# A change to a kernel

A Trainium2 kernel in Tile for eight cores. Each change is traced through the code before it is run; then its result is given, and at the end why.

## The inputs

From the reference program:

~~~python
kernel_name = 'mk_adj_resnorm_d1_adj_r2_c4870f'
_drawn_inputs = setup_float32
def setup_float32(seed: int=0):
    np.random.seed(seed)
    _w = jnp.asarray
    def _rec_inputs():
        import jax
        import jax.numpy as jnp
        _gk = jax.random.key(0)
        x = -0.001547 + 1.001 * jax.random.normal(jax.random.fold_in(_gk, 1), (1354, 64), jnp.float32)
        _w = (1.0 + jnp.arange(1354, dtype=jnp.float32)) ** (-0.5)
        _w = _w / _w.mean()
        _pij = jnp.clip(0.0118168 * _w[:, None] * _w[None, :], 0.0, 1.0)
        _a = jax.random.uniform(jax.random.fold_in(_gk, 2), (1354, 1354)) < _pij
        _a = jnp.logical_or(_a, jnp.eye(1354, dtype=bool))
        _af = _a.astype(jnp.float32)
        _af = _af * jax.random.uniform(jax.random.fold_in(_gk, 3), (1354, 1354), jnp.float32, 0.05, 1)
        adj = _af
        return (x, adj)
    x, adj = _rec_inputs()
    def _L0_gnn_setup():
        import jax, jax.numpy as jnp
        import numpy as np
        def _laplacian(A):
            d = jnp.sum(A, axis=-1)
            dinv = 1.0 / jnp.sqrt(d)
            return A * dinv[:, None] * dinv[None, :]
        def _poly(A, theta):
            t = jax.nn.sigmoid(theta)
            N = A.shape[-1]
            P = jnp.eye(N, dtype=A.dtype)
            seg = P
            for i in range(theta.shape[0]):
                seg = seg @ A
                P = P + seg * t[i]
            return P
        key = jax.random.key(0)
        k1, k2, k3, k4 = jax.random.split(key, 4)
        N, DIN, DOUT, K_CHEB = (2048, 64, 64, 2)
        return {'x': jax.random.normal(k1, (N, DIN), dtype=jnp.float32), 'A': jax.random.uniform(k2, (N, N), dtype=jnp.float32), 'theta': jax.random.normal(k3, (K_CHEB,), dtype=jnp.float32), 'W': jax.random.normal(k4, (DOUT, DIN), dtype=jnp.float32) / np.float32(np.sqrt(DIN)), 'b': jnp.zeros((DOUT,), dtype=jnp.float32), 'k': 4}
    _L0_gnn_all = _L0_gnn_setup()
    _L0_gnn_in = {k: v for k, v in _L0_gnn_all.items() if k in ('theta', 'W', 'b')}
    del _L0_gnn_all
    return {'x': x, 'adj': adj, 'L0_gnn_theta': _L0_gnn_in['theta'], 'L0_gnn_W': _L0_gnn_in['W'], 'L0_gnn_b': _L0_gnn_in['b']}
def setup_float32(seed=0):
    import zlib
    import numpy as np
    out = dict(_drawn_inputs(seed))
    spreads = {'L0_gnn_b': (0.0, 0.1)}
    factors = {'L0_gnn_theta': 64.0}
    for name, (base, spread) in spreads.items():
        noise = np.random.default_rng([zlib.crc32(name.encode()), seed]).standard_normal(out[name].shape)
        drawn = base * np.exp(spread * noise) if base else spread * noise
        out[name] = jnp.asarray(drawn.astype(out[name].dtype))
    for name, factor in factors.items():
        out[name] = (out[name] * factor).astype(out[name].dtype)
    return out
def setup_inputs():
    return {k: jnp.asarray(v).astype(jnp.bfloat16) for k, v in setup_float32(0).items()}
~~~

## The kernel

This version passes the check below.

~~~python
import numpy as np
import concourse.bass as bass
from concourse import mybir
BF = mybir.dt.bfloat16
F32 = mybir.dt.float32
ALU = mybir.AluOpType
ACTF = mybir.ActivationFunctionType
ET = mybir.EngineType
N = 1354
R = 176
NT = 11
NB = 11
HB = (80, 96)
HO = (0, 80)
def region(b, h):
    c, o = (b // 2, b % 2) if b < 6 else ((3, 0), (4, 0), (3, 1), (5, 0), (4, 1))[b - 6]
    return c, o * R + HO[h]
def col(t):
    return 2 * t if t < 5 else 2 * (t - 5) + 1
CH = [(0, 256), (256, 512), (512, 768), (768, 1024), (1024, 1280), (1280, N)]
def input_shard_spec():
    return {}
def kernel(tc, ins, outs):
    nc = tc.nc
    x, A, theta, W, bias, out = (
        ins["x"], ins["adj"], ins["L0_gnn_theta"], ins["L0_gnn_W"], ins["L0_gnn_b"], outs[0],
    )
    G8 = [list(range(8))]
    sync = mybir.DependencyInfo(mybir.DependencyClass.Sync, mybir.DependencyReason.DATA)
    tab = np.zeros((8, 128, 16), np.float32)
    for r in range(8):
        for m in range(16):
            tab[r, 16 * r + m, m] = 1.0
    tabd = nc.inline_tensor(tab.reshape(1024, 16), name="rank_rows")
    pid = nc.sync.partition_id()
    apid = nc.scalar.partition_id()
    with tc.sbuf_pool(name="sb", bufs=1) as sb, tc.psum_pool(name="ps", bufs=2) as pp, tc.psum_pool(name="pT", bufs=1) as pT:
        def ps(shape, dt=F32):
            return pp.tile(shape, dt, tag="ps", name="ps")
        def st(shape, dt, name):
            return sb.tile(shape, dt, name=name)
        Aa = st([128, NT, N], BF, "Aa")
        own = st([96, 2, 8 * R], BF, "own")
        ATf = st([128, NT * R + 32], BF, "ATf")
        Lf = st([128, NT * R + 32], BF, "Lf")
        AT = ATf[:, 0:NT * R].rearrange("p (t r) -> p t r", r=R)
        L = Lf[:, 0:NT * R].rearrange("p (t r) -> p t r", r=R)
        E = st([128, 16], F32, "E")
        Ed = st([128, 12, 16], F32, "Ed")
        junk = st([96, 2, N], BF, "junk")
        ident = st([128, 128], BF, "ident")
        idf = st([128, 128], F32, "idf")
        zz = st([128, 2 * R], BF, "zz")
        xj = st([128, 10, 64], BF, "xj")
        xl = st([74, 64], BF, "xl")
        xT = st([64, NB, 128], BF, "xT")
        cen = st([64, 64], BF, "cen")
        xW = st([128, NB, 64], BF, "xW")
        Wt = st([64, 64], BF, "Wt")
        WT = st([64, 64], BF, "WT")
        xo = st([96, 2, 64], BF, "xo")
        bb = st([96, 64], BF, "bb")
        xb = st([96, 2, 64], F32, "xb")
        xbm = st([96, 2], F32, "xbm")
        th = st([128, 2], BF, "th")
        tt = st([128, 2], F32, "tt")
        eps = st([96, 1], F32, "eps")
        warm = st([96, 1], F32, "warm")
        sg = [st([128, 2 * R], BF, f"sg{i}") for i in range(3)]
        Gh = [st([128, 2 * R + 32], BF, f"Gh{i}") for i in range(3)]
        xWh = st([128, 6, 64], BF, "xWh")
        xbc = st([96, 2, 64], F32, "xbc")
        sco = st([96, 2], F32, "sco")
        epb = st([96, 2], F32, "epb")
        W6 = (2 * R, 2 * R, 2 * R, 2 * R, 2 * R, R)
        Gt = [st([128, W6[i]], F32, f"G{i}") for i in range(6)]
        St = [st([128, W6[i] + 32], BF, f"S{i}") for i in range(6)]
        dk = st([128, 12], F32, "dk")
        sel = st([36, 12], BF, "sel")
        lk = st([128, 12], F32, "lk")
        rd = st([128, 12], F32, "rd")
        u0 = st([128, 12, 1], BF, "u0")
        yk = st([128, 12], F32, "yk")
        u1 = st([128, 12, 2], BF, "u1")
        yo = st([96, 2], F32, "yo")
        wo = st([96, 2], F32, "wo")
        res = st([96, 2, 64], BF, "res")
        every = st([88, 16, 64], BF, "every")
        dp = st([96, 2, 2], F32, "dp")
        dsum = st([96, 2], F32, "dsum")
        sdo = st([96, 2], F32, "sdo")
        sto = st([96, 2], F32, "sto")
        yt = st([96, 2], F32, "yt")
        co = st([96, 2], F32, "co")
        cj = st([128, 12], F32, "cj")
        e = st([128, 12], F32, "e")
        ic3 = st([128, 3, 12], BF, "ic3")
        icS = st([36, 128], BF, "icS")
        icT = st([36, 12, 128], BF, "icT")
        t8 = st([96, 2, 8], F32, "t8")
        top = st([96, 2, 15, 8], F32, "top")
        TT = st([128, 2, 3, 8, 32], F32, "TT")
        cand = st([128, 2, 3, 3, 8], F32, "cand")
        with tc.collective(replica_groups=G8, shared_outs=[dk[:], yk[:], cj[:], every[:]], sems=5) as cc, \
                tc.manual_schedule(engines={ET.PE, ET.Activation, ET.DVE, ET.SP, ET.Pool}):
            s_d, s_y, s_w, s_o, s_p = cc.sems
            nc.vector.memset(eps[:], 1e-5)
            nc.scalar.dma_start(out=th[:], in_=theta[:].partition_broadcast(128))
            nc.scalar.activation(warm[:], eps[:], ACTF.Sigmoid)
            def own_rows(dst, src, eng, pid, eng1, r1):
                v = src[0:1280, :].rearrange("(b m) j -> b m j", m=128)
                ra = nc.s_assert_within(pid * 16 + 1280 - ((pid + 3) >> 3) * 48, 0, 1344,
                                        skip_runtime_bounds_check_because="16 * rank + 1280, 48 less from rank 5 on")
                rb = nc.s_assert_within((pid & 3) * 16 + 1290, 0, 1348,
                                        skip_runtime_bounds_check_because="16 * (rank mod 4) + 1290")
                eng.dma_start(out=dst[0:80, 0], in_=v[0:5, bass.ds(pid * 16, 16), :])
                eng1.dma_start(out=dst[0:80, 1], in_=v[5:10, bass.ds(r1 * 16, 16), :])
                eng.dma_start(out=dst[80:90, 1], in_=src[bass.ds(ra, 10), :])
                eng.dma_start(out=dst[90:96, 1], in_=src[bass.ds(rb, 6), :])
            def load_rows(i, t0=0, t1=10, after=None):
                c0, c1 = CH[i]
                d = nc.sync.dma_start(out=Aa[:, t0:t1, c0:c1],
                                      in_=A[128 * t0:128 * t1, c0:c1].rearrange("(t p) j -> p t j", p=128))
                if after is not None:
                    tc.add_manual_dep(d.ins, after.ins.name, sync,
                                      reason="exchanges go ahead of the rows in the DMA queue")
            def load_last(i, after=None):
                c0, c1 = CH[i]
                d = nc.sync.dma_start(out=Aa[0:74, 10, c0:c1], in_=A[1280:N, c0:c1])
                if after is not None:
                    tc.add_manual_dep(d.ins, after.ins.name, sync,
                                      reason="exchanges go ahead of the rows in the DMA queue")
            own_rows(own[:, :, 0:N], A, nc.sync, pid, nc.scalar, apid)
            nc.sync.dma_start(out=xj[:], in_=x[0:1280, :].rearrange("(p b) f -> p b f", b=10))
            load_rows(0, 0, 7)
            nc.sync.dma_start(out=E[:], in_=tabd[bass.ds(pid * 128, 128), :])
            nc.gpsimd.memset(ident[:], 0.0)
            nc.gpsimd.affine_select(out=ident[:], in_=ident[:], compare_op=ALU.not_equal, fill=1.0, base=0,
                                    pattern=[[-1, 128]], channel_multiplier=1)
            nc.gpsimd.dma_start(out=xl[:], in_=x[1280:N, :])
            nc.gpsimd.dma_start(out=Wt[:], in_=W[:, :])
            nc.gpsimd.memset(cen[:], -1.0 / 64)
            nc.gpsimd.affine_select(out=cen[:], in_=cen[:], compare_op=ALU.not_equal, fill=1.0 - 1.0 / 64, base=0,
                                    pattern=[[-1, 64]], channel_multiplier=1)
            nc.gpsimd.memset(sel[:], 0.0)
            for z in range(3):
                nc.gpsimd.affine_select(out=sel[:], in_=sel[:], compare_op=ALU.not_equal, fill=1.0, base=-12 * z,
                                        pattern=[[-1, 12]], channel_multiplier=1)
            nc.vector.memset(zz[:], 0.0)
            nc.vector.memset(own[:, :, N:8 * R], 0.0)
            nc.vector.memset(Gt[4][:], 0.0)
            nc.vector.memset(Gt[5][:], 0.0)
            for i in range(6):
                nc.vector.memset(St[i][:, W6[i]:], 0.0)
            for i in range(3):
                nc.vector.memset(Gh[i][:, 2 * R:], 0.0)
            nc.vector.memset(xo[:], 0.0)
            nc.vector.memset(dp[:], 0.5)
            nc.vector.memset(ATf[:, NT * R:], 0.0)
            nc.vector.memset(Lf[:, NT * R:], 0.0)
            nc.vector.memset(top[:], 0.0)
            nc.vector.memset(t8[:], 0.0)
            nc.vector.tensor_copy(idf[:], ident[:])
            nc.scalar.activation(tt[:], th[:], ACTF.Sigmoid)
            nc.scalar.activation(warm[:], eps[:], ACTF.Abs_reciprocal_sqrt)
            Tf = [pT.tile([128, 512], F32, tag=f"T{i}", name="T") for i in range(6)]
            Tb = [v[:, 0:2 * R] for v in Tf]
            def pair(v):
                return v.rearrange("p (o r) -> p o r", r=R)
            def t_zero(c):
                nc.tensor.matmul(Tb[c][:], zz[:, 0:128], zz[:], start=True, stop=False, skip_group_check=True)
            for c in (0, 1, 2, 3, 4, 5, 0, 1, 2, 3, 4):
                t_zero(c)
            nc.gpsimd.dma_start(out=bb[:], in_=bias[:].partition_broadcast(96))
            gpid = nc.gpsimd.partition_id()
            def own_sum(h, k):
                m = HB[h]
                i = nc.vector.tensor_scalar(junk[0:m, h, 0:k], own[0:m, h, 0:k], 1.0, 0.0, ALU.mult, ALU.add,
                                            accum_out=dp[0:m, h, 0:1])
                nc.scalar.activation(junk[0:m, h, k:N], own[0:m, h, k:N], ACTF.Copy, accum_out=dp[0:m, h, 1:2])
                return i
            def own_t(h, pa, ts):
                m = HB[h]
                return [nc.tensor.transpose(pa[:, k, 0:m], own[0:m, h, 128 * t:128 * t + 128], ident[0:m, 0:m])
                        for k, t in enumerate(ts)]
            v0, v2, v3 = (Tb[c][:].bitcast(BF) for c in (0, 2, 3))
            pa0 = v3[:, 0:640].rearrange("p (t m) -> p t m", m=80)
            pa3 = v0[:, 0:240].rearrange("p (t m) -> p t m", m=80)
            pa2 = v0[:, 240:336].unsqueeze(1)
            px1 = v2[0:64, 0:256].rearrange("p (b n) -> p b n", n=128)
            pxl = v2[0:64, 256:330]
            own_sum(0, 900)
            own_t(0, pa0, range(8))
            own_t(0, pa3, range(8, 11))
            di = own_sum(1, 900)
            nc.vector.tensor_tensor(dsum[:], dp[:, :, 0], dp[:, :, 1], ALU.add)
            own_pat = "R (b s) f -> S (R s) (b f)"
            inc = cc.remote_dma_broadcast_einops(dk[:], dsum[:], remote_sem=s_d, repeat=own_pat, sizes={"s": 16, "b": 6})
            cc.wait_inc(s_d, inc, acquire=[dk[:]])
            pa1 = ps([128, 10, 96], BF)
            oi = own_t(1, pa1, range(10))
            own_t(1, pa2, [10])
            nc.vector.tensor_copy(AT[:, 8:, 0:80], pa3)
            nc.vector.tensor_copy(AT[:, 10, 80:R], pa2[:, 0, :])
            nc.vector.tensor_copy(AT[:, 0:8, 0:80], pa0)
            nc.scalar.copy(AT[:, 5:10, 80:R], pa1[:, 5:10])
            nc.vector.tensor_copy(AT[:, 0:5, 80:R], pa1[:, 0:5])
            load_rows(0, 7, 10, oi[4])
            load_last(0)
            load_rows(1, 0, 5)
            xTv = xT[:, 0:10, :].rearrange("d b p -> d (b p)").rearrange("d (p b) -> d b p", b=10)
            px0 = ps([64, 8, 128], BF)
            for b in range(8, 10):
                nc.tensor.transpose(px1[:, b - 8, :], xj[:, b, :], ident[:])
            nc.tensor.transpose(pxl, xl[:], ident[0:74, 0:74])
            nc.scalar.copy(xTv[:, 8:10], px1)
            nc.scalar.copy(xT[:, 10, 0:74], pxl)
            for b in range(8):
                nc.tensor.transpose(px0[:, b, :], xj[:, b, :], ident[:])
            t_zero(3)
            t_zero(2)
            def t_init(c):
                o, i = ((pair(Tb[c][:]), AT[:, 2 * c:2 * c + 2, :]) if c < 3 else
                        (pair(Tb[c][:]), AT[:, 6:9:2, :] if c == 3 else AT[:, 7:11:3, :]) if c < 5 else
                        (Tb[5][:, 0:R], AT[:, 9, :]))
                nc.scalar.activation(o, i, ACTF.Copy, scale=tt[:, 0:1])
            def t_diag(*bs):
                c, o = region(bs[0], 0)
                o += 16 * bs[0]
                k = col(bs[0])
                if len(bs) == 1:
                    v, d = Tb[c][:, o:o + 16], Ed[:, k, :]
                else:
                    v = Tf[c][:, o:o + 384].rearrange("p (o w) -> p o w", w=192)[:, :, 0:16]
                    d = Ed[:, k:col(bs[1]) + 1:col(bs[1]) - k, :]
                nc.vector.tensor_tensor(v, v, d, ALU.add)
            nc.scalar.activation(u0[:, :, 0], dk[:], ACTF.Abs_reciprocal_sqrt)
            nc.scalar.activation(sdo[:], dsum[:], ACTF.Abs_reciprocal_sqrt)
            nc.vector.reciprocal(rd[:], dk[:])
            nc.scalar.activation(lk[:], rd[:], ACTF.Copy, scale=tt[:, 1:2])
            def scale_rows(eng, t):
                k = slice(col(t), col(t) + 1)
                if eng is nc.scalar:
                    nc.scalar.activation(L[:, t, :], AT[:, t, :], ACTF.Copy, scale=lk[:, k])
                elif eng is nc.gpsimd:
                    eng.tensor_scalar(L[:, t, :], AT[:, t, :], lk[:, k], None, ALU.mult)
                elif t < 2:
                    return eng.tensor_scalar(L[:, t, :], AT[:, t, :], rd[:, k], tt[:, 1:2], ALU.mult, ALU.mult)
                else:
                    return eng.tensor_scalar(L[:, t, :], AT[:, t, :], lk[:, k], None, ALU.mult)
            li = [scale_rows(nc.vector, t) for t in (0, 1, 2, 3, 4, 6, 10)]
            scale_rows(nc.gpsimd, 9)
            scale_rows(nc.scalar, 5)
            def matvec(pv, m, v):
                for h in range(2):
                    for t in range(NT):
                        o = t * R + HO[h]
                        nc.tensor.matmul(pv[:, h], m[:, o:o + 128], v[:, col(t)],
                                         start=False, stop=(t == NT - 1), skip_group_check=True)
            py = Tb[5][:, R:R + 2].unsqueeze(2)
            matvec(py, ATf, u0)
            nc.scalar.copy(yo[:].unsqueeze(2), py[0:96])
            scale_rows(nc.scalar, 8)
            scale_rows(nc.scalar, 7)
            inc = cc.remote_dma_broadcast_einops(yk[:], yo[:], remote_sem=s_y, repeat=own_pat, sizes={"s": 16, "b": 6})
            cc.wait_inc(s_y, inc, acquire=[yk[:]])
            nc.gpsimd.tensor_tensor(Ed[:], E[:].unsqueeze(1).to_broadcast([128, 12, 16]),
                                    dk[:].unsqueeze(2).to_broadcast([128, 12, 16]), ALU.mult)
            nc.vector.tensor_copy(u1[:, :, 0], yk[:])
            nc.vector.tensor_tensor(u1[:, :, 1], yk[:], u1[:, :, 0], ALU.subtract)
            nc.vector.tensor_tensor(sdo[:], sdo[:], dsum[:], ALU.mult)
            nc.vector.tensor_scalar(sto[:], sdo[:], tt[0:96, 0:1], None, ALU.mult)
            for h in range(2):
                nc.vector.scalar_tensor_tensor(yt[:, h:h + 1], yo[:, h:h + 1], sto[:, h:h + 1], dsum[:, h:h + 1], ALU.mult, ALU.add)
            load_rows(1, 5, 10, li[0])
            load_last(1)
            load_rows(2, 0, 5)
            load_rows(2, 5, 10)
            load_last(2)
            def block(b, ts=range(NT), h=None):
                n = 128 if b < 10 else 74
                c, o = region(b, h or 0)
                i0, i1 = (0, R) if h is None else (HO[h], HO[h] + HB[h])
                for t in ts:
                    k = 128 if t < 10 else 74
                    nc.tensor.matmul(Tb[c][0:n, o:o + i1 - i0], Aa[0:k, t, 128 * b:128 * b + n], L[0:k, t, i0:i1],
                                     start=(b == 0 and t == 0), stop=(t == NT - 1), skip_group_check=True)
            block(0, (0,))
            pw = ps([64, 64])
            nc.tensor.matmul(pw[:], Wt[:], cen[:], start=True, stop=True, skip_group_check=True)
            nc.scalar.copy(WT[:], pw[:])
            block(0, (1, 5, 2, 3, 9, 4, 8, 6, 10, 7))
            t_init(1)
            nc.scalar.copy(xTv[:, 0:8], px0[:])
            t_init(2)
            block(1, range(4))
            pz = Tb[5][:, R + 8:R + 12].rearrange("p (h z) -> p h z", z=2)
            matvec(pz, Lf, u1)
            block(1, range(4, NT))
            t_diag(2, 3)
            nc.vector.tensor_reduce(wo[:], pz[0:96], mybir.AxisListType.X, ALU.add)
            for h in range(2):
                wi = nc.vector.scalar_tensor_tensor(wo[:, h:h + 1], wo[:, h:h + 1], sdo[:, h:h + 1], yt[:, h:h + 1],
                                               ALU.mult, ALU.add)
            ci = nc.scalar.activation(co[:], wo[:], ACTF.Abs_reciprocal_sqrt)
            inc = cc.remote_dma_broadcast_einops(cj[:], co[:], remote_sem=s_w, repeat=own_pat, sizes={"s": 16, "b": 6})
            own_rows(xo, x, nc.gpsimd, gpid, nc.gpsimd, gpid)
            cc.wait_inc(s_w, inc, acquire=[cj[:]])
            load_rows(3, 0, 5, wi)
            load_rows(3, 5, 10)
            load_last(3)
            load_rows(4, 0, 5)
            load_rows(4, 5, 10)
            load_last(4)
            load_rows(5)
            load_last(5)
            t_init(3)
            t_init(4)
            t_diag(4)
            t_diag(5)
            nc.vector.scalar_tensor_tensor(pair(Tb[0][:]), AT[:, 0:2, :], tt[:, 0:1], pair(Tb[0][:]), ALU.mult, ALU.add)
            t_diag(0, 1)
            block(2)
            block(3)
            nc.vector.reciprocal(e[:], cj[:])
            nc.vector.tensor_scalar(e[:], e[:], -0.5, None, ALU.mult)
            nc.vector.tensor_copy(ic3[:, 0], e[:])
            nc.vector.tensor_copy(ic3[:, 2], e[:])
            nc.vector.tensor_tensor(ic3[:, 1], e[:], ic3[:, 0], ALU.subtract)
            t_init(5)
            for b in (6, 7, 8, 10, 9):
                t_diag(b)
            def xw(g):
                bs = range(0, 6) if g == 0 else range(6, NB)
                px = ps([128, 6, 64], F32)
                for b in bs:
                    n = 128 if b < 10 else 74
                    nc.tensor.matmul(px[0:n, b - bs[0], :], xT[:, b, 0:n], WT[:], start=True, stop=True,
                                     skip_group_check=True)
                if g == 0:
                    nc.scalar.activation(xWh[:], px[:], ACTF.Copy, scale=0.5)
                else:
                    nc.scalar.copy(xW[:, 6:10, :], px[:, 0:4])
                    nc.scalar.copy(xW[0:74, 10, :], px[0:74, 4])
            def icvec():
                pi = ps([36, 128], BF)
                nc.tensor.transpose(pi[:], ic3[:].rearrange("p z c -> p (z c)"), ident[:])
                nc.scalar.copy(icS[:], pi[:])
            def evac(b, h=None):
                c, o = region(b, h or 0)
                n = 128 if b < 10 else 74
                w = R if h is None else HB[h]
                nc.scalar.activation(Gt[c][0:n, o:o + w], Tb[c][0:n, o:o + w], ACTF.Copy, scale=cj[0:n, col(b):col(b) + 1])
            F, Z = 1, 0
            def to_rows(dst, b, h):
                c, o = region(b, h)
                n = 128 if b < 10 else 74
                nc.tensor.transpose(dst, Gt[c][0:n, o:o + HB[h]], idf[0:n, 0:n])
            def squares(c):
                for h in range(2):
                    nc.vector.transpose(TT[:, h, :, 2 * c:2 * c + 2, :].rearrange("p c k b -> p k c b"),
                                        pair(Gt[c][:])[:, :, HO[h]:HO[h] + 96].rearrange("p k (c b) -> p k c b", b=32))
            def square(b, hs=(1, 0)):
                for h in hs:
                    c, o = region(b, h)
                    nc.vector.transpose(TT[:, h, :, b, :], Gt[c][:, o:o + 96].rearrange("p (c b) -> p c b", b=32))
            def square_max(p, hs=(1, 0), ks=range(3)):
                k0, k1 = ((0, 4), (4, 6), (6, 8))[p]
                for k in ks:
                    for h in hs:
                        nc.vector.max(cand[:, h, k, p, :], TT[:, h, k, k0:k1, :].rearrange("p k b -> p (k b)"))
            def gather_max():
                P, V, C = nc.gpsimd.tensor_copy, nc.vector.tensor_copy, nc.scalar.copy
                for k, cps in enumerate(((P, P, P, P), (C, C, P, P), (V, V, V, C))):
                    for q in range(4):
                        cps[q](top[32 * k:32 * k + 32, :, 3 * q:3 * q + 3, :], cand[32 * q:32 * q + 32, :, k])
            def centre_own(part):
                p = nc.gpsimd
                if part == 0:
                    p.tensor_tensor(sco[:], wo[:], co[:], ALU.mult)
                    p.tensor_scalar(epb[:], wo[:], 1e-5, None, ALU.mult)
                elif part == 1:
                    p.tensor_tensor(xb[:], xo[:], bb[:].unsqueeze(1).to_broadcast([96, 2, 64]), ALU.add)
                else:
                    p.tensor_scalar(xbm[:], xbm[:], 1.0 / 64, None, ALU.mult)
                    p.tensor_tensor(xb[:], xb[:], xbm[:].unsqueeze(2).to_broadcast([96, 2, 64]), ALU.subtract)
                    p.tensor_tensor(xbc[:], xb[:], sco[:].unsqueeze(2).to_broadcast([96, 2, 64]), ALU.mult)
            def keep_warm(k):
                for c in range(k):
                    nc.tensor.matmul(Tb[c % 4][:], zz[:, 0:128], zz[:], start=False, stop=False, skip_group_check=True)
            def icmask(k0, k1):
                nc.gpsimd.tensor_tensor(icT[:, k0:k1], icS[:].unsqueeze(1).to_broadcast([36, k1 - k0, 128]),
                                        sel[:, k0:k1].unsqueeze(2).to_broadcast([36, k1 - k0, 128]), ALU.mult)
            for b in range(4):
                evac(b)
            block(4)
            xw(0)
            squares(0)
            squares(1)
            square_max(0)
            nc.scalar.copy(Gh[0][:, 0:2 * R], Gt[0][:])
            nc.scalar.copy(Gh[1][:, 0:2 * R], Gt[1][:])
            block(5)
            evac(4)
            evac(5)
            icvec()
            xw(1)
            centre_own(0)
            icmask(0, 9)
            centre_own(1)
            squares(2)
            square_max(1)
            block(6)
            evac(6)
            nc.scalar.copy(Gh[2][:, 0:2 * R], Gt[2][:])
            square(6)
            block(7)
            evac(7)
            square(7)
            square_max(2)
            pr = [None, None]
            def aggregate(b, src, xs, h, last, first=False):
                n = 128 if b < 10 else 74
                c, o = region(b, h)
                m = 128 if h == 0 or src is Gh else HB[h]
                nc.tensor.matmul(pr[h][0:m, :], src[c][0:n, o:o + m], xs[0:n, b, :],
                                 start=first, stop=last, skip_group_check=True)
            def early(h):
                m = HB[h]
                for b in range(6):
                    aggregate(b, Gh, xWh, h, False, b == 0)
            def pm_rows(h):
                n = 128
                c, o = region(8, h)
                v = Tf[h][0:HB[h], 2 * R:2 * R + 128]
                nc.tensor.matmul(v, Gt[c][0:n, o:o + HB[h]], idf[:], start=False, stop=True, is_transpose=True,
                                 skip_group_check=True)
                return v
            def top_last(h):
                nc.vector.max(top[0:HB[h], h, 12, :], pm[h])
            def top_rows(h):
                nc.vector.max(top[0:HB[h], h, 13, :], pn[h][0:HB[h], :])
            def top_final(h):
                nc.vector.max(t8[0:HB[h], h, :], top[0:HB[h], h].rearrange("p c e -> p (c e)"))
            pm, pn = [None, None], [None, None]
            block(8, h=F)
            evac(8, F)
            block(9, h=F)
            evac(9, F)
            block(10, range(0, 3), h=F)
            pm[F] = pm_rows(F)
            top_last(F)
            block(10, range(3, NT), h=F)
            evac(10, F)
            gather_max()
            icmask(9, 12)
            pn[F] = ps([96, 202])
            block(8, range(0, 5), h=Z)
            to_rows(pn[F][0:HB[F], 0:128], 9, F)
            block(8, range(5, NT), h=Z)
            evac(8, Z)
            to_rows(pn[F][0:HB[F], 128:202], 10, F)
            nc.vector.tensor_reduce(xbm[:], xb[:], mybir.AxisListType.X, ALU.add)
            centre_own(2)
            top_rows(F)
            top_final(F)
            block(9, h=Z)
            evac(9, Z)
            pm[Z] = pm_rows(Z)
            th3 = st([96, 2, 36], BF, "th3")
            thT = st([36, R], BF, "thT")
            pt = [None, None]
            sq = st([96, 2, 64], F32, "sq")
            vs = st([96, 2], F32, "vs")
            rs = st([96, 2], F32, "rs")
            def threshold(h, between=None):
                m = HB[h]
                nc.vector.tensor_tensor(th3[0:m, h, 0:24], t8[0:m, h, 3:4].to_broadcast([m, 24]),
                                        t8[0:m, h, 4:5].to_broadcast([m, 24]), ALU.add)
                if between is not None:
                    between()
                nc.vector.scalar_tensor_tensor(th3[0:m, h, 24:36], t8[0:m, h, 3:4].to_broadcast([m, 12]), t8[0:m, h, 4:5],
                                               th3[0:m, h, 0:12], ALU.add, ALU.subtract)
            def threshold_row(h):
                pt[h] = Tf[2][0:36, 2 * R:2 * R + HB[h]] if h == F else prz[0:36, 64:64 + HB[h]]
                nc.tensor.matmul(pt[h], th3[0:HB[h], h, :], ident[0:HB[h], 0:HB[h]], start=False, stop=True,
                                 skip_group_check=True)
            def threshold_copy(h):
                nc.scalar.copy(thT[:, HO[h]:HO[h] + HB[h]], pt[h][:, 0:HB[h]])
            def compare(h, bs):
                for b in bs:
                    c, o = region(b, h)
                    n = 128 if b < 10 else 74
                    nc.tensor.matmul(Tb[c][0:n, o:o + HB[h]], icT[:, col(b), 0:n], thT[:, HO[h]:HO[h] + HB[h]],
                                     start=False, stop=True, skip_group_check=True)
            def half(v, c, h):
                if c < 5:
                    return pair(v[c][:, 0:2 * R])[:, :, HO[h]:HO[h] + HB[h]]
                return v[c][:, HO[h]:HO[h] + HB[h]]
            def direct(c, h):
                nc.vector.scalar_tensor_tensor(half(St, c, h), half(Tb, c, h), 0.0, half(Gt, c, h), ALU.is_ge, ALU.mult)
            def sign(c, h):
                nc.scalar.activation(half(sg, c, h), half(Tb, c, h), ACTF.Sign)
            def signed(eng, c, h):
                eng.tensor_tensor(half(St, c, h), half(sg, c, h), half(Gh, c, h), ALU.mult)
            def own_part(h):
                m = HB[h]
                nc.tensor.matmul(pr[h], idf[0:m, :], xbc[0:m, h, :], start=False, stop=False, skip_group_check=True)
            def late(h, bs, last=True):
                for b in bs:
                    aggregate(b, St, xWh if b < 6 else xW, h, last and b == bs[-1])
            def normalise(h):
                m = HB[h]
                nc.scalar.activation(sq[0:m, h, :], pr[h][0:m], ACTF.Square, accum_out=vs[0:m, h:h + 1])
                nc.scalar.activation(rs[0:m, h:h + 1], vs[0:m, h:h + 1], ACTF.Abs_reciprocal_sqrt, bias=epb[0:m, h:h + 1],
                                     scale=1.0 / 64)
                if h == F:
                    nc.vector.tensor_scalar(res[0:m, h, :], pr[h][0:m], rs[0:m, h:h + 1], None, ALU.mult)
                else:
                    nc.scalar.activation(res[0:m, h, :], pr[h][0:m], ACTF.Copy, scale=rs[0:m, h:h + 1])
            block(10, h=Z)
            evac(10, Z)
            def spare_rows(b, c):
                n = 128 if b < 10 else 74
                g, o = region(b, Z)
                v = Tf[c][0:HB[Z], 2 * R:2 * R + n]
                nc.tensor.matmul(v, Gt[g][0:n, o:o + HB[Z]], idf[0:n, 0:n], start=False, stop=True, is_transpose=True,
                                 skip_group_check=True)
                nc.vector.max(top[0:HB[Z], Z, b + 4, :], v)
            threshold(F, lambda: top_last(Z))
            spare_rows(9, 5)
            pr[F] = ps([128, 64])
            early(F)
            threshold_row(F)
            threshold_copy(F)
            spare_rows(10, 4)
            top_final(Z)
            prz = ps([128, 144])
            pr[Z] = prz[:, 0:64]
            early(Z)
            compare(F, (6, 8, 0, 1, 2, 3, 9, 4, 5, 7, 10))
            sign(0, F)
            signed(nc.gpsimd, 0, F)
            sign(1, F)
            signed(nc.gpsimd, 1, F)
            sign(2, F)
            own_part(F)
            threshold(Z)
            direct(3, F)
            threshold_row(Z)
            threshold_copy(Z)
            direct(5, F)
            direct(4, F)
            signed(nc.vector, 2, F)
            late(F, (6, 8, 9), False)
            compare(Z, (6, 8, 0, 1, 7, 10, 2, 3, 9, 4, 5))
            own_part(Z)
            sign(0, Z)
            signed(nc.gpsimd, 0, Z)
            direct(3, Z)
            sign(1, Z)
            sign(2, Z)
            direct(4, Z)
            direct(5, Z)
            signed(nc.vector, 1, Z)
            signed(nc.vector, 2, Z)
            late(F, (7, 10, 4, 5, 0, 1, 2, 3))
            normalise(F)
            late(Z, (6, 8, 7, 10, 9, 0, 1, 2, 3, 4, 5))
            normalise(Z)
            incs = [None, None]
            for h in (F, Z):
                m = HB[h]
                incs[h] = cc.remote_dma_broadcast_einops(every[40 * h:40 * h + m // 2], res[0:m, h, :], remote_sem=(s_o, s_p)[h],
                                                         repeat="R (b s) f -> S (b R) s f", sizes={"s": 16, "b": m // 16})
            ov = out[0:1344, :].rearrange("(p r) f -> p (r f)", r=16)
            ev = every[:].rearrange("p s f -> p (s f)")
            cc.wait_inc(s_p, incs[1], acquire=[every[40:88]])
            nc.sync.dma_start(out=ov[40:84], in_=ev[40:84])
            nc.gpsimd.dma_start(out=out[1344:N, :].rearrange("r f -> (r f)").unsqueeze(0), in_=ev[84:85, 0:640])
            cc.wait_inc(s_o, incs[0], acquire=[every[0:40]])
            nc.sync.dma_start(out=ov[0:40], in_=ev[0:40])
~~~

## The check

Each version is built for the chip and then run in the instruction-level simulator with its race detector on. The run must end, and the outputs must be finite and agree with the reference within bounds. A version can fail by a data race, a semaphore race, a deadlock, NaN or inf, wrong values, a read of memory that it has not written, or a refusal by the build. The simulator fills memory that was never written with NaN and refuses most reads of bytes that still belong to an earlier tile. Tile gives a tile its slot at its first write; tiles of one tag take their slots in the order in which the code first writes them, while other ready work may be reordered; a deadlock over slots is found when the kernel is built.

## Change 1, to the kernel above

~~~diff
--- before.py
+++ after.py
@@ -7,16 +7,16 @@
 ACTF = mybir.ActivationFunctionType
 ET = mybir.EngineType
 N = 1354
-R = 176
+R = 170
 NT = 11
 NB = 11
-HB = (80, 96)
+HB = (80, 90)
 HO = (0, 80)
 def region(b, h):
     c, o = (b // 2, b % 2) if b < 6 else ((3, 0), (4, 0), (3, 1), (5, 0), (4, 1))[b - 6]
     return c, o * R + HO[h]
 def col(t):
-    return 2 * t if t < 5 else 2 * (t - 5) + 1
+    return 10 if t == 10 else 2 * t if t < 5 else 2 * (t - 5) + 1
 CH = [(0, 256), (256, 512), (512, 768), (768, 1024), (1024, 1280), (1280, N)]
 def input_shard_spec():
     return {}
@@ -27,11 +27,14 @@
     )
     G8 = [list(range(8))]
     sync = mybir.DependencyInfo(mybir.DependencyClass.Sync, mybir.DependencyReason.DATA)
-    tab = np.zeros((8, 128, 16), np.float32)
+    tab = np.zeros((8, 128, 26), np.float32)
     for r in range(8):
         for m in range(16):
             tab[r, 16 * r + m, m] = 1.0
-    tabd = nc.inline_tensor(tab.reshape(1024, 16), name="rank_rows")
+        for m in range(min(10, 74 - 10 * r)):
+            tab[r, 10 * r + m, 16 + m] = 1.0
+    tabd = nc.inline_tensor(tab.reshape(1024, 26), name="rank_rows")
+    oned = nc.inline_tensor(np.ones((48, 1), np.float32), name="ones")
     pid = nc.sync.partition_id()
     apid = nc.scalar.partition_id()
     with tc.sbuf_pool(name="sb", bufs=1) as sb, tc.psum_pool(name="ps", bufs=2) as pp, tc.psum_pool(name="pT", bufs=1) as pT:
@@ -40,13 +43,13 @@
         def st(shape, dt, name):
             return sb.tile(shape, dt, name=name)
         Aa = st([128, NT, N], BF, "Aa")
-        own = st([96, 2, 8 * R], BF, "own")
-        ATf = st([128, NT * R + 32], BF, "ATf")
-        Lf = st([128, NT * R + 32], BF, "Lf")
+        own = st([96, 2, 128 * NT], BF, "own")
+        ATf = st([128, NT * R + 48], BF, "ATf")
+        Lf = st([128, NT * R + 48], BF, "Lf")
         AT = ATf[:, 0:NT * R].rearrange("p (t r) -> p t r", r=R)
         L = Lf[:, 0:NT * R].rearrange("p (t r) -> p t r", r=R)
-        E = st([128, 16], F32, "E")
-        Ed = st([128, 12, 16], F32, "Ed")
+        E = st([128, 26], F32, "E")
+        Ed = st([128, 11, 16], F32, "Ed")
         junk = st([96, 2, N], BF, "junk")
         ident = st([128, 128], BF, "ident")
         idf = st([128, 128], F32, "idf")
@@ -67,41 +70,42 @@
         eps = st([96, 1], F32, "eps")
         warm = st([96, 1], F32, "warm")
         sg = [st([128, 2 * R], BF, f"sg{i}") for i in range(3)]
-        Gh = [st([128, 2 * R + 32], BF, f"Gh{i}") for i in range(3)]
+        Gh = [st([128, 2 * R + 48], BF, f"Gh{i}") for i in range(3)]
         xWh = st([128, 6, 64], BF, "xWh")
         xbc = st([96, 2, 64], F32, "xbc")
         sco = st([96, 2], F32, "sco")
         epb = st([96, 2], F32, "epb")
         W6 = (2 * R, 2 * R, 2 * R, 2 * R, 2 * R, R)
-        Gt = [st([128, W6[i]], F32, f"G{i}") for i in range(6)]
-        St = [st([128, W6[i] + 32], BF, f"S{i}") for i in range(6)]
-        dk = st([128, 12], F32, "dk")
-        sel = st([36, 12], BF, "sel")
-        lk = st([128, 12], F32, "lk")
-        rd = st([128, 12], F32, "rd")
-        u0 = st([128, 12, 1], BF, "u0")
-        yk = st([128, 12], F32, "yk")
-        u1 = st([128, 12, 2], BF, "u1")
+        Gt = [st([128, W6[i] + 80], F32, f"G{i}") for i in range(6)]
+        St = [st([128, W6[i] + 48], BF, f"S{i}") for i in range(6)]
+        dk = st([128, 11], F32, "dk")
+        sel = st([33, 11], BF, "sel")
+        lk = st([128, 11], F32, "lk")
+        rd = st([128, 11], F32, "rd")
+        u0 = st([128, 11, 1], BF, "u0")
+        yk = st([128, 11], F32, "yk")
+        u1 = st([128, 11, 2], BF, "u1")
         yo = st([96, 2], F32, "yo")
         wo = st([96, 2], F32, "wo")
         res = st([96, 2, 64], BF, "res")
-        every = st([88, 16, 64], BF, "every")
+        every = st([80, 16, 64], BF, "every")
+        every10 = st([8, 10, 64], BF, "every10")
         dp = st([96, 2, 2], F32, "dp")
         dsum = st([96, 2], F32, "dsum")
         sdo = st([96, 2], F32, "sdo")
         sto = st([96, 2], F32, "sto")
         yt = st([96, 2], F32, "yt")
         co = st([96, 2], F32, "co")
-        cj = st([128, 12], F32, "cj")
-        e = st([128, 12], F32, "e")
-        ic3 = st([128, 3, 12], BF, "ic3")
-        icS = st([36, 128], BF, "icS")
-        icT = st([36, 12, 128], BF, "icT")
+        cj = st([128, 11], F32, "cj")
+        e = st([128, 11], F32, "e")
+        ic3 = st([128, 3, 11], BF, "ic3")
+        icS = st([33, 128], BF, "icS")
+        icT = st([33, 11, 128], BF, "icT")
         t8 = st([96, 2, 8], F32, "t8")
         top = st([96, 2, 15, 8], F32, "top")
         TT = st([128, 2, 3, 8, 32], F32, "TT")
         cand = st([128, 2, 3, 3, 8], F32, "cand")
-        with tc.collective(replica_groups=G8, shared_outs=[dk[:], yk[:], cj[:], every[:]], sems=5) as cc, \
+        with tc.collective(replica_groups=G8, shared_outs=[dk[:], yk[:], cj[:], every[:], every10[:]], sems=5) as cc, \
                 tc.manual_schedule(engines={ET.PE, ET.Activation, ET.DVE, ET.SP, ET.Pool}):
             s_d, s_y, s_w, s_o, s_p = cc.sems
             nc.vector.memset(eps[:], 1e-5)
@@ -109,14 +113,13 @@
             nc.scalar.activation(warm[:], eps[:], ACTF.Sigmoid)
             def own_rows(dst, src, eng, pid, eng1, r1):
                 v = src[0:1280, :].rearrange("(b m) j -> b m j", m=128)
-                ra = nc.s_assert_within(pid * 16 + 1280 - ((pid + 3) >> 3) * 48, 0, 1344,
-                                        skip_runtime_bounds_check_because="16 * rank + 1280, 48 less from rank 5 on")
-                rb = nc.s_assert_within((pid & 3) * 16 + 1290, 0, 1348,
-                                        skip_runtime_bounds_check_because="16 * (rank mod 4) + 1290")
+                ra = nc.s_assert_within(pid * 10 + 1280, 0, 1350)
+                rb = nc.s_assert_within(pid * 10 + 1284 - ((pid + 1) >> 3) * 70, 0, 1348,
+                                        skip_runtime_bounds_check_because="10 * rank + 1284, 70 less on rank 7")
                 eng.dma_start(out=dst[0:80, 0], in_=v[0:5, bass.ds(pid * 16, 16), :])
                 eng1.dma_start(out=dst[0:80, 1], in_=v[5:10, bass.ds(r1 * 16, 16), :])
-                eng.dma_start(out=dst[80:90, 1], in_=src[bass.ds(ra, 10), :])
-                eng.dma_start(out=dst[90:96, 1], in_=src[bass.ds(rb, 6), :])
+                eng.dma_start(out=dst[80:84, 1], in_=src[bass.ds(ra, 4), :])
+                eng.dma_start(out=dst[84:90, 1], in_=src[bass.ds(rb, 6), :])
             def load_rows(i, t0=0, t1=10, after=None):
                 c0, c1 = CH[i]
                 d = nc.sync.dma_start(out=Aa[:, t0:t1, c0:c1],
@@ -137,6 +140,9 @@
             nc.gpsimd.memset(ident[:], 0.0)
             nc.gpsimd.affine_select(out=ident[:], in_=ident[:], compare_op=ALU.not_equal, fill=1.0, base=0,
                                     pattern=[[-1, 128]], channel_multiplier=1)
+            nc.gpsimd.memset(yk[64:128, 10:11], 0.0)
+            nc.gpsimd.memset(cj[64:128, 10:11], 1.0)
+            nc.gpsimd.dma_start(out=dk[80:128, 10:11], in_=oned[:, :])
             nc.gpsimd.dma_start(out=xl[:], in_=x[1280:N, :])
             nc.gpsimd.dma_start(out=Wt[:], in_=W[:, :])
             nc.gpsimd.memset(cen[:], -1.0 / 64)
@@ -144,10 +150,13 @@
                                     pattern=[[-1, 64]], channel_multiplier=1)
             nc.gpsimd.memset(sel[:], 0.0)
             for z in range(3):
-                nc.gpsimd.affine_select(out=sel[:], in_=sel[:], compare_op=ALU.not_equal, fill=1.0, base=-12 * z,
-                                        pattern=[[-1, 12]], channel_multiplier=1)
+                nc.gpsimd.affine_select(out=sel[:], in_=sel[:], compare_op=ALU.not_equal, fill=1.0, base=-11 * z,
+                                        pattern=[[-1, 11]], channel_multiplier=1)
             nc.vector.memset(zz[:], 0.0)
-            nc.vector.memset(own[:, :, N:8 * R], 0.0)
+            nc.vector.memset(own[:, :, N:], 0.0)
+            for i in range(4):
+                nc.vector.memset(Gt[i][:, W6[i]:], 0.0)
+            nc.vector.memset(Gt[3][:, R:R + 8], 0.0)
             nc.vector.memset(Gt[4][:], 0.0)
             nc.vector.memset(Gt[5][:], 0.0)
             for i in range(6):
@@ -186,7 +195,7 @@
             v0, v2, v3 = (Tb[c][:].bitcast(BF) for c in (0, 2, 3))
             pa0 = v3[:, 0:640].rearrange("p (t m) -> p t m", m=80)
             pa3 = v0[:, 0:240].rearrange("p (t m) -> p t m", m=80)
-            pa2 = v0[:, 240:336].unsqueeze(1)
+            pa2 = v0[:, 240:330].unsqueeze(1)
             px1 = v2[0:64, 0:256].rearrange("p (b n) -> p b n", n=128)
             pxl = v2[0:64, 256:330]
             own_sum(0, 900)
@@ -194,10 +203,14 @@
             own_t(0, pa3, range(8, 11))
             di = own_sum(1, 900)
             nc.vector.tensor_tensor(dsum[:], dp[:, :, 0], dp[:, :, 1], ALU.add)
-            own_pat = "R (b s) f -> S (R s) (b f)"
-            inc = cc.remote_dma_broadcast_einops(dk[:], dsum[:], remote_sem=s_d, repeat=own_pat, sizes={"s": 16, "b": 6})
+            def share_rows(dst, src, sem):
+                inc = cc.remote_dma_broadcast_einops(dst[:, 0:10], src[0:80, :], remote_sem=sem,
+                                                     repeat="R (b s) f -> S (R s) (b f)", sizes={"s": 16, "b": 5})
+                return inc + cc.remote_dma_broadcast_einops(dst[0:80, 10:11], src[80:90, 1:2], remote_sem=sem,
+                                                            repeat="R s f -> S (R s) f", sizes={"s": 10})
+            inc = share_rows(dk, dsum, s_d)
             cc.wait_inc(s_d, inc, acquire=[dk[:]])
-            pa1 = ps([128, 10, 96], BF)
+            pa1 = ps([128, 10, 90], BF)
             oi = own_t(1, pa1, range(10))
             own_t(1, pa2, [10])
             nc.vector.tensor_copy(AT[:, 8:, 0:80], pa3)
@@ -229,9 +242,10 @@
                 o += 16 * bs[0]
                 k = col(bs[0])
                 if len(bs) == 1:
-                    v, d = Tb[c][:, o:o + 16], Ed[:, k, :]
+                    w = 16 if bs[0] < 10 else 10
+                    v, d = Tb[c][:, o:o + w], Ed[:, k, 0:w]
                 else:
-                    v = Tf[c][:, o:o + 384].rearrange("p (o w) -> p o w", w=192)[:, :, 0:16]
+                    v = Tf[c][:, o:o + 2 * (R + 16)].rearrange("p (o w) -> p o w", w=R + 16)[:, :, 0:16]
                     d = Ed[:, k:col(bs[1]) + 1:col(bs[1]) - k, :]
                 nc.vector.tensor_tensor(v, v, d, ALU.add)
             nc.scalar.activation(u0[:, :, 0], dk[:], ACTF.Abs_reciprocal_sqrt)
@@ -262,10 +276,11 @@
             nc.scalar.copy(yo[:].unsqueeze(2), py[0:96])
             scale_rows(nc.scalar, 8)
             scale_rows(nc.scalar, 7)
-            inc = cc.remote_dma_broadcast_einops(yk[:], yo[:], remote_sem=s_y, repeat=own_pat, sizes={"s": 16, "b": 6})
+            inc = share_rows(yk, yo, s_y)
             cc.wait_inc(s_y, inc, acquire=[yk[:]])
-            nc.gpsimd.tensor_tensor(Ed[:], E[:].unsqueeze(1).to_broadcast([128, 12, 16]),
-                                    dk[:].unsqueeze(2).to_broadcast([128, 12, 16]), ALU.mult)
+            nc.gpsimd.tensor_tensor(Ed[:, 0:10], E[:, 0:16].unsqueeze(1).to_broadcast([128, 10, 16]),
+                                    dk[:, 0:10].unsqueeze(2).to_broadcast([128, 10, 16]), ALU.mult)
+            nc.gpsimd.tensor_tensor(Ed[:, 10, 0:10], E[:, 16:26], dk[:, 10:11].to_broadcast([128, 10]), ALU.mult)
             nc.vector.tensor_copy(u1[:, :, 0], yk[:])
             nc.vector.tensor_tensor(u1[:, :, 1], yk[:], u1[:, :, 0], ALU.subtract)
             nc.vector.tensor_tensor(sdo[:], sdo[:], dsum[:], ALU.mult)
@@ -303,7 +318,7 @@
                 wi = nc.vector.scalar_tensor_tensor(wo[:, h:h + 1], wo[:, h:h + 1], sdo[:, h:h + 1], yt[:, h:h + 1],
                                                ALU.mult, ALU.add)
             ci = nc.scalar.activation(co[:], wo[:], ACTF.Abs_reciprocal_sqrt)
-            inc = cc.remote_dma_broadcast_einops(cj[:], co[:], remote_sem=s_w, repeat=own_pat, sizes={"s": 16, "b": 6})
+            inc = share_rows(cj, co, s_w)
             own_rows(xo, x, nc.gpsimd, gpid, nc.gpsimd, gpid)
             cc.wait_inc(s_w, inc, acquire=[cj[:]])
             load_rows(3, 0, 5, wi)
@@ -343,7 +358,7 @@
                     nc.scalar.copy(xW[:, 6:10, :], px[:, 0:4])
                     nc.scalar.copy(xW[0:74, 10, :], px[0:74, 4])
             def icvec():
-                pi = ps([36, 128], BF)
+                pi = ps([33, 128], BF)
                 nc.tensor.transpose(pi[:], ic3[:].rearrange("p z c -> p (z c)"), ident[:])
                 nc.scalar.copy(icS[:], pi[:])
             def evac(b, h=None):
@@ -359,7 +374,7 @@
             def squares(c):
                 for h in range(2):
                     nc.vector.transpose(TT[:, h, :, 2 * c:2 * c + 2, :].rearrange("p c k b -> p k c b"),
-                                        pair(Gt[c][:])[:, :, HO[h]:HO[h] + 96].rearrange("p k (c b) -> p k c b", b=32))
+                                        pair(Gt[c][:, HO[h]:HO[h] + 2 * R])[:, :, 0:96].rearrange("p k (c b) -> p k c b", b=32))
             def square(b, hs=(1, 0)):
                 for h in hs:
                     c, o = region(b, h)
@@ -389,8 +404,8 @@
                 for c in range(k):
                     nc.tensor.matmul(Tb[c % 4][:], zz[:, 0:128], zz[:], start=False, stop=False, skip_group_check=True)
             def icmask(k0, k1):
-                nc.gpsimd.tensor_tensor(icT[:, k0:k1], icS[:].unsqueeze(1).to_broadcast([36, k1 - k0, 128]),
-                                        sel[:, k0:k1].unsqueeze(2).to_broadcast([36, k1 - k0, 128]), ALU.mult)
+                nc.gpsimd.tensor_tensor(icT[:, k0:k1], icS[:].unsqueeze(1).to_broadcast([33, k1 - k0, 128]),
+                                        sel[:, k0:k1].unsqueeze(2).to_broadcast([33, k1 - k0, 128]), ALU.mult)
             for b in range(4):
                 evac(b)
             block(4)
@@ -398,8 +413,8 @@
             squares(0)
             squares(1)
             square_max(0)
-            nc.scalar.copy(Gh[0][:, 0:2 * R], Gt[0][:])
-            nc.scalar.copy(Gh[1][:, 0:2 * R], Gt[1][:])
+            nc.scalar.copy(Gh[0][:, 0:2 * R], Gt[0][:, 0:2 * R])
+            nc.scalar.copy(Gh[1][:, 0:2 * R], Gt[1][:, 0:2 * R])
             block(5)
             evac(4)
             evac(5)
@@ -412,7 +427,7 @@
             square_max(1)
             block(6)
             evac(6)
-            nc.scalar.copy(Gh[2][:, 0:2 * R], Gt[2][:])
+            nc.scalar.copy(Gh[2][:, 0:2 * R], Gt[2][:, 0:2 * R])
             square(6)
             block(7)
             evac(7)
@@ -453,7 +468,7 @@
             block(10, range(3, NT), h=F)
             evac(10, F)
             gather_max()
-            icmask(9, 12)
+            icmask(9, 11)
             pn[F] = ps([96, 202])
             block(8, range(0, 5), h=Z)
             to_rows(pn[F][0:HB[F], 0:128], 9, F)
@@ -467,22 +482,22 @@
             block(9, h=Z)
             evac(9, Z)
             pm[Z] = pm_rows(Z)
-            th3 = st([96, 2, 36], BF, "th3")
-            thT = st([36, R], BF, "thT")
+            th3 = st([96, 2, 33], BF, "th3")
+            thT = st([33, R], BF, "thT")
             pt = [None, None]
             sq = st([96, 2, 64], F32, "sq")
             vs = st([96, 2], F32, "vs")
             rs = st([96, 2], F32, "rs")
             def threshold(h, between=None):
                 m = HB[h]
-                nc.vector.tensor_tensor(th3[0:m, h, 0:24], t8[0:m, h, 3:4].to_broadcast([m, 24]),
-                                        t8[0:m, h, 4:5].to_broadcast([m, 24]), ALU.add)
+                nc.vector.tensor_tensor(th3[0:m, h, 0:22], t8[0:m, h, 3:4].to_broadcast([m, 22]),
+                                        t8[0:m, h, 4:5].to_broadcast([m, 22]), ALU.add)
                 if between is not None:
                     between()
-                nc.vector.scalar_tensor_tensor(th3[0:m, h, 24:36], t8[0:m, h, 3:4].to_broadcast([m, 12]), t8[0:m, h, 4:5],
-                                               th3[0:m, h, 0:12], ALU.add, ALU.subtract)
+                nc.vector.scalar_tensor_tensor(th3[0:m, h, 22:33], t8[0:m, h, 3:4].to_broadcast([m, 11]), t8[0:m, h, 4:5],
+                                               th3[0:m, h, 0:11], ALU.add, ALU.subtract)
             def threshold_row(h):
-                pt[h] = Tf[2][0:36, 2 * R:2 * R + HB[h]] if h == F else prz[0:36, 64:64 + HB[h]]
+                pt[h] = Tf[2][0:33, 2 * R:2 * R + HB[h]] if h == F else prz[0:33, 64:64 + HB[h]]
                 nc.tensor.matmul(pt[h], th3[0:HB[h], h, :], ident[0:HB[h], 0:HB[h]], start=False, stop=True,
                                  skip_group_check=True)
             def threshold_copy(h):
@@ -570,13 +585,17 @@
             normalise(Z)
             incs = [None, None]
             for h in (F, Z):
-                m = HB[h]
-                incs[h] = cc.remote_dma_broadcast_einops(every[40 * h:40 * h + m // 2], res[0:m, h, :], remote_sem=(s_o, s_p)[h],
-                                                         repeat="R (b s) f -> S (b R) s f", sizes={"s": 16, "b": m // 16})
-            ov = out[0:1344, :].rearrange("(p r) f -> p (r f)", r=16)
+                incs[h] = cc.remote_dma_broadcast_einops(every[40 * h:40 * h + 40], res[0:80, h, :], remote_sem=(s_o, s_p)[h],
+                                                         repeat="R (b s) f -> S (b R) s f", sizes={"s": 16, "b": 5})
+                if h == 1:
+                    incs[h] += cc.remote_dma_broadcast_einops(every10[:], res[80:90, h, :], remote_sem=s_p,
+                                                              repeat="R s f -> S R s f", sizes={"s": 10})
+            ov = out[0:1280, :].rearrange("(p r) f -> p (r f)", r=16)
             ev = every[:].rearrange("p s f -> p (s f)")
-            cc.wait_inc(s_p, incs[1], acquire=[every[40:88]])
-            nc.sync.dma_start(out=ov[40:84], in_=ev[40:84])
-            nc.gpsimd.dma_start(out=out[1344:N, :].rearrange("r f -> (r f)").unsqueeze(0), in_=ev[84:85, 0:640])
+            ev10 = every10[:].rearrange("p s f -> p (s f)")
+            cc.wait_inc(s_p, incs[1], acquire=[every[40:80], every10[:]])
+            nc.sync.dma_start(out=ov[40:80], in_=ev[40:80])
+            nc.gpsimd.dma_start(out=out[1280:1350, :].rearrange("(p r) f -> p (r f)", r=10), in_=ev10[0:7])
+            nc.gpsimd.dma_start(out=out[1350:N, :].rearrange("r f -> (r f)").unsqueeze(0), in_=ev10[7:8, 0:256])
             cc.wait_inc(s_o, incs[0], acquire=[every[0:40]])
             nc.sync.dma_start(out=ov[0:40], in_=ev[0:40])
~~~

### Trace

1. Hunks in order.
   - `R` becomes 170 and `HB` becomes (80, 90). `col(10)` becomes 10.
   - `tab` has 26 columns, and a constant `oned` [48,1] is new.
   - `own` is 128*11 = 1408 wide. `ATf`, `Lf`, `Gh` and `St` have 48 pad columns, and `Gt` has 80.
   - Per-column tiles go from 12 to 11 columns, and the 36-row ones to 33. `every10` [8,10,64] joins the shared outputs.
   - `own_rows` gets new `ra` and `rb`, with 4 and 6 rows.
   - `yk`, `cj` and `dk` get prefills. `sel` uses base -11z. The `Gt` pads are cleared.
   - `pa2` and `pa1` shrink to 90 columns.
   - `share_rows` sends twice on one semaphore (`s_d`, `s_y`, `s_w`).
   - `t_diag`, `Ed`, `squares`, `icmask` and `threshold` are resized.
   - The final exchange and stores use `every10`.

2. Row ownership. For rank r, `ra` = 1280+10r. Rank 0 takes 1280..1283, and `rb` = 1284 takes 1284..1289. Rank 3 takes 1310..1313 and 1314..1319. Rank 7 has `ra` = 1350, rows 1350..1353, which end exactly at N. Its `rb` = 1354-70 = 1284, six duplicate rows. Both asserted limits, 1350 and 1348, hold. `own[90:96,1]` columns below N are now unwritten. Its readers are `own_sum` and `own_t`, both cut at `m = HB[h]` = 90, so those bytes are never read. `dp` is prefilled with 0.5, so `dsum[90:96,1]` is 1.

3. Exchange columns. The first send maps 80 rows as b=5, s=16 to columns 2b+h, 0..9, which matches `col(t)` for t<10. The second maps `src[80:90,1:2]` to partition 10R+s of column 10, rows 0..79. Rows 74..79 are rank 7's duplicates: finite and positive. Both sends raise the same semaphore, and the single wait takes the sum of both increments, so neither send alone can satisfy it.

4. Are rows 80..127 of column 10 initialised before use? `dk[80:128,10:11]` comes from a DMA of ones, disjoint from the peers' rows 0..79. `yk[64:128,10:11]` and `cj[64:128,10:11]` come from memsets. All three tiles are therefore whole when `reciprocal`, `u0`, `u1` and `e` read them. Partition 64 with 64 partitions ends at 128.

5. Those two memsets overlap the remote rows 64..79. Could a peer's `yk` write come before the local memset? A peer sends `yk` after `matvec(py, ATf, u0)`, which reads `u0`, hence `dk`, hence follows `wait_inc(s_d, ...)` with this core's `dk` contribution counted. The memset stands well before that send in the Pool stream. Which engine issues the send, and what the collective's ready signals wait for, is not in the printed lines. For `cj` there is one more exchange of distance. The `dk` prefill, which has no earlier exchange behind it, avoids the overlap entirely. No unordered pair is shown by the printed code, though this ordering remains a residual risk.

6. Matvec spans. Offsets are t*170+HO[h]; the first is 0..127, t=5 with h=1 reads 930..1057, and the last reads 1780..1907. `ATf` and `Lf` have 1918 columns with 1870.. cleared. Output rows 90..95 of half 1 are sums over the next tile's columns: finite, never sent. `py` sits at columns 170..171 and `pz` at 178..181 of bank 5, beyond its 170 result columns and inside the 340 zeroed ones.

7. Transposes into PSUM. `pa1` takes 10*90*2 = 1800 bytes, under 2 KiB. Each run of 90 two-byte elements starts at 180k bytes, a multiple of 4, and has even length. The Trainium skill on PSUM says 2-byte transposes write in pairs as whole words, so every element lands properly. `pa2` at 240:330 follows `pa3`, which ends at 240.

8. Diagonals. For a pair (2,3): offset 32, then 170+48 = 218, a difference of 186 = R+16, as written. The slice ends at 32+372 = 404, inside 512. For b=10 the offset is 170+160 = 330, width 10, ending at 340. `Ed[:,10,0:10]` is written from `E[:,16:26]`; rank 7 has only four ones there, fitting its four real rows.

9. `squares(c)` for h=1 takes `Gt[c][:, 80:420]`, in pairs of 170, first 96 columns: 80..175 and 250..345. `Gt` is 420 wide, and 340.. is cleared for banks 0..3. Columns 170..175 belong to the neighbouring block and become rows 90..95 only, which no later `m`-limited use takes. `square(6)` reads `Gt[3]` up to 175 before block 8 is evacuated; `nc.vector.memset(Gt[3][:, R:R + 8], 0.0)` supplies it. `square(7)` uses `Gt[4]`, cleared whole.

10. Spare PSUM columns. `pm_rows` uses 340..467, `threshold_row(F)` 340..429 of bank 2, and `spare_rows` at most 340..467. All lie under 512. Do stale bits there make `start=False` accumulate? `t_zero` writes only 0..339 with `start=True`, which clears the bank's bits, and no later matmul touches 340 onward before these. First writes therefore overwrite.

11. Aggregation. `Gh` reads reach 250+128 = 378 of 388, with the pad cleared. `St` with m=128 occurs for h=0 only, reaching 298; columns 80..127 were filled by the F calls, which precede `late(Z, ...)`. With h=1, m=90 ends at 340.

12. Thresholds. `sel` row 11z+c selects column c over 33 rows. `th3` fills 0:22 with the rounded sum and 22:33 with the residual, the order matching `ic3`. `icmask(0,9)` and `icmask(9,11)` cover every `col(b)`. `prz` ends at 64+80 = 144.

13. Output. `every[40h + 8b + R]` holds 16-row group R of block 5h+b, so `ov` rows 0..79 are rows 0..1279. `every10[0:7]` gives rows 1280..1349, and row 7's first 256 elements give 1350..1353. The wait on `s_p` covers both sends and acquires both tiles. The duplicates in `every10[7]` are not stored.

14. Every widened or shortened span closes numerically. The riskiest new access is the memset of `yk[64:128,10:11]` over remotely written rows; the `s_d` exchange before any peer's `yk` send is what separates them. The forecast is a pass, with a possible data race there as the main reserve.

Verdict before the run: it passes the check (chance of passing: 73 in 100).

### Result

The version passed the check.

## Why change 1 passed

A near version read memory that it had not written, or went out of bounds:

~~~text
concourse.bass_interp.WorkerFailure: Worker process crashed during simulation: 1 (exit code 1), 2 (exit code 1), 3 (exit code 1), 4 (exit code 1), 5 (exit code 1), 7 (exit code 1), 8 (exit code 1)
Worker 1 raised RuntimeError: Attempt to read data for sbuf tensor G3_145 (id: 44) accessed memory that's partially uninitialized
(The other workers' errors are in this exception's `raised`, and on stderr.)
~~~

From that version to this one:

~~~diff
--- before.py
+++ after.py
@@ -157,4 +157,5 @@
             for i in range(4):
                 nc.vector.memset(Gt[i][:, W6[i]:], 0.0)
+            nc.vector.memset(Gt[3][:, R:R + 8], 0.0)
             nc.vector.memset(Gt[4][:], 0.0)
             nc.vector.memset(Gt[5][:], 0.0)
~~~

The tightest spot is the vector transpose in `square(6)`. For h=1 it reads `Gt[c][:, o:o + 96]` with c=3 and o=80, so columns 80..175. `evac(6)` fills only columns 0..169 of that tile. Columns 170..175 belong to block 8, and `evac(8, F)` and `evac(8, Z)` write 250..339 and 170..249 after `square(6)` in the code. `nc.vector.memset(Gt[3][:, R:R + 8], 0.0)` gives 170..177 a value first.

The near version lacks exactly that line, and its message names the tile: "sbuf tensor G3_145 ... partially uninitialized". The message names no instruction; the h=1 transpose of `square(6)` is the likely reader.

The rule, that a vector read such as this one may not touch unwritten bytes, comes from the check and the message. The zeros are harmless: by way of `TT` and `cand` they reach only rows 90..95 of `top`, and later uses stop at `HB[1]` = 90.

At R = 176 the same slice ended at column 175, the last column that `evac(6)` wrote. The sibling reads have their own cover: `square(7)` by the whole clear of `Gt[4]`, and `squares(0)` to `squares(2)` by evacuating both blocks first and clearing from column 340.

The trace in hindsight. Step 9 decided it: it computed the read of `Gt[3]` "up to 175 before block 8 is evacuated" and named the memset that supplies it, which is the line the near version lacks. 

Step 14 ranked the `yk` memset as riskiest, while the near version's run puts the demonstrated break at step 9's line. Step 5 leaves open which engine issues the send, which is not printed. The pass settles that the detector found no race between the memsets of `yk` and `cj` and the peers' writes. It does not settle that order on a chip.

To carry over. When a row pitch shrinks but a fixed 96-column transpose keeps its width, compute its last column against what has been written by then, tile by tile, where the neighbouring region is filled later.
